# A change to a kernel

A Trainium2 kernel in raw Bass. Each change is traced through the code before it is run; then its result is given, and at the end why.

## The inputs

From the reference program:

~~~python
kernel_name = 'mk_decoder_preln_d4_seqx_r8_1f1ff6'
~~~

The reference program's inputs, by name, type and shape:

~~~text
x: float32 [8, 256, 128]
ctx_1024: float32 [8, 512, 128]
mask_BxSxS2_ik1: int32 [8, 256, 512]
mask_SxS2_ik0: int32 [256, 512]
L0_attn_wq: float32 [128, 1024]
L0_attn_wk_down: float32 [128, 64]
L0_attn_wv_down: float32 [128, 64]
L0_attn_wk_up: float32 [32, 128]
L0_attn_wv_up: float32 [32, 128]
L0_attn_wo: float32 [1024, 128]
L0_xattn_w_q: float32 [128, 128]
L0_xattn_w_k: float32 [128, 128]
L0_xattn_w_v: float32 [128, 128]
L0_xattn_w_o: float32 [128, 128]
L0_ffn_gate_w: float32 [16, 128]
L0_ffn_w1: float32 [16, 128, 512]
L0_ffn_w2: float32 [16, 512, 128]
L1_attn_Wq: float32 [8, 128, 16]
L1_attn_bq: float32 [8, 16]
L1_attn_Wk: float32 [8, 128, 16]
L1_attn_bk: float32 [8, 16]
L1_attn_Wv: float32 [8, 128, 16]
L1_attn_bv: float32 [8, 16]
L1_attn_Wc2q: float32 [8, 16, 8]
L1_attn_bc2q: float32 [8, 8]
L1_attn_Wo: float32 [128, 128]
L1_attn_bo: float32 [128]
L1_attn_g1: float32 [128]
L1_attn_beta1: float32 [128]
L1_attn_g2: float32 [128]
L1_attn_beta2: float32 [128]
L1_attn_W1: float32 [128, 512]
L1_attn_b1: float32 [512]
L1_attn_Wm: float32 [512, 8]
L1_attn_bm: float32 [8]
L1_attn_Wqo: float32 [8, 512]
L1_attn_bqo: float32 [512]
L1_attn_W2: float32 [512, 128]
L1_attn_b2: float32 [128]
L1_xattn_Wq: float32 [128, 128]
L1_xattn_bq: float32 [128]
L1_xattn_Wk: float32 [128, 128]
L1_xattn_bk: float32 [128]
L1_xattn_Wv: float32 [128, 128]
L1_xattn_bv: float32 [128]
L1_xattn_Wo: float32 [128, 128]
L1_xattn_bo: float32 [128]
L1_ffn_gate_query: float32 [16, 128]
L1_ffn_log_temp: float32 []
L1_ffn_w1: float32 [16, 128, 512]
L1_ffn_b1: float32 [16, 512]
L1_ffn_w2: float32 [16, 512, 128]
L1_ffn_b2: float32 [16, 128]
L2_attn_Wq: float32 [128, 1024]
L2_attn_Wkv: float32 [128, 512]
L2_attn_Wo: float32 [1024, 128]
L2_attn_bo: float32 [128]
L2_xattn_Wq: float32 [128, 128]
L2_xattn_bq: float32 [128]
L2_xattn_Wk: float32 [128, 128]
L2_xattn_bk: float32 [128]
L2_xattn_Wv: float32 [128, 128]
L2_xattn_bv: float32 [128]
L2_ffn_gate_w: float32 [8, 128]
L2_ffn_expert_gate: float32 [8, 352, 128]
L2_ffn_expert_up: float32 [8, 352, 128]
L2_ffn_expert_down: float32 [8, 128, 352]
L2_ffn_shared_gate: float32 [352, 128]
L2_ffn_shared_up: float32 [352, 128]
L2_ffn_shared_down: float32 [128, 352]
L3_attn_Wa: float32 [3072, 128]
L3_attn_Wout_w: float32 [128, 1024]
L3_attn_Wout_b: float32 [128]
L3_xattn_Wq: float32 [128, 128]
L3_xattn_bq: float32 [128]
L3_xattn_Wk: float32 [128, 128]
L3_xattn_bk: float32 [128]
L3_xattn_Wv: float32 [128, 128]
L3_xattn_bv: float32 [128]
L3_xattn_Wo: float32 [128, 128]
L3_xattn_bo: float32 [128]
L3_ffn_router_w: float32 [32, 128]
L3_ffn_router_b: float32 [32]
L3_ffn_weights1: float32 [32, 128, 32]
L3_ffn_bias1: float32 [32, 32]
L3_ffn_weights2: float32 [32, 32, 128]
L3_ffn_bias2: float32 [32, 128]
~~~

## The kernel

This version passes the check below. Parts that the changes do not touch are left out, as marked.

~~~python
import concourse.bass as bass
from concourse import mybir
from concourse.alu_op_type import AluOpType as ALU
from contextlib import ExitStack
import numpy as np
F32 = mybir.dt.float32
BF16 = mybir.dt.bfloat16
I32 = mybir.dt.int32
U32 = mybir.dt.uint32
ACT = mybir.ActivationFunctionType
AX = mybir.AxisListType.X
P = 128
B = 8
S = 256
QT = S // P
NT = B * QT
KX = 512
EPS = 1e-5
QUARTER = 4
MAX_ROW = 72
STACK = MAX_ROW + 3
M_LATER = 2
M1_AT = 1
RING = 8
BANK = 512
MASKED_FINITE = -1e9
MASKED = -1e30
class Step:
    def __init__(self, sem, per_pass):
        self.sem, self.per_pass = sem, per_pass
    def after(self, b, k):
        return b * self.per_pass + (k + 1)
def wait_step(eng, step, b, k):
    eng.wait_ge(step.sem, step.after(b, k))
class Semaphores:
    def __init__(self, nc, ctx, prefix):
        self.nc, self.ctx, self.prefix, self.used, self.steps = nc, ctx, prefix, [], []
    def __call__(self, name):
        self.used.append(self.ctx.enter_context(self.nc.semaphore(self.prefix + name)))
        return self.used[-1]
    def step(self, name, per_pass):
        self.steps.append(Step(self(name), per_pass))
        return self.steps[-1]
    def start(self, eng):
        for step in self.steps:
            eng.sem_inc(step.sem, 1)
    def clear(self):
        numbers = sorted(s.num for s in self.used)
        runs = []
        for n in numbers:
            if runs and runs[-1][1] == n:
                runs[-1][1] = n + 1
            else:
# ... lines 54 to 56 left out
            def _(sp):
                for first, end in runs:
                    sp.sem_clear(range(first, end))
def attention(nc, x_sb, const, w, cfg):
    H, hd, nkeys = cfg["heads"], cfg["hd"], cfg["nkeys"]
    causal, cross, rope = cfg.get("causal"), cfg.get("cross"), cfg.get("rope")
    masked, latent = cfg.get("masked"), cfg.get("latent")
    mask_each = cfg.get("mask_each")
    masked = masked or mask_each
    qk_bias, out_bias = cfg.get("qk_bias"), cfg.get("out_bias")
    scale = cfg["scale"]
# ... lines 68 to 72 left out
    small = hd < 32
    gh = 4 if small else hpc
    groups = H // gh
    hpu = 1 if nkeys == KX else 2
    units = H // hpu
    if causal:
# ... lines 79 to 84 left out
    with ExitStack() as ctx:
        sb = lambda n, s, d=F32: ctx.enter_context(nc.sbuf_tensor(cfg["name"] + n, s, d))
        ps = lambda n, s, d=F32: ctx.enter_context(nc.psum_tensor(cfg["name"] + n, s, d))
        sem = Semaphores(nc, ctx, cfg["name"])
        w_q = sb("w_q", [P, nqc * P])
        w_k = sb("w_k", [P, 64 if latent else nkc * P])
        w_v = sb("w_v", [P, 64 if latent else vcols])
        w_o = sb("w_o", [P, 1 if small else groups, P])
        if rope:
            w_qr = sb("w_qr", [P, nqc * P])
            w_kr = sb("w_kr", [P, nkc * P])
            cos_sin = sb("cos_sin", [P, 2, S])
            turned = sb("turned", [P, 2, 2, S])
        if latent:
            k_up = sb("k_up", [64, nkc, P])
            v_up = sb("v_up", [64, vcols])
            lat = sb("lat", [64, 2, S])
        if qk_bias:
            b_q = sb("b_q", [P, 1])
            b_k = sb("b_k", [P, 1])
            b_v = sb("b_v", [P, P])
        if out_bias:
            b_o = sb("b_o", [P, P])
        if masked:
            mask_q = sb("mask_q", [P, QT, KX], BF16)
            mask_k = sb("mask_k", [P, 2, nkt, S], BF16)
            mask_in = sb("mask_in", [P, 2 if mask_each else 1, 1024], I32)
        if mask_each:
            row_max = sb("row_max", [P, QT])
            some = sb("some", [P, QT])
            some_diag = sb("some_diag", [P, QT, P], BF16)
            some_row = sb("some_row", [P, S])
        stats = sb("stats", [P, QT, 6])
        mean_var = sb("mean_var", [P, QT, 2])
        rstd = sb("rstd", [P, QT])
        fill = sb("fill", [P, 1])
        xn = sb("xn", [P, QT, P])
        xT = sb("xT", [P, S])
        sources = sb("src", [P, 2 if small else 1, KX]) if cross else None
        def source(par):
            return sources[:, par if small else 0, :] if cross else xT[:]
        if small:
            whole = {"q": sb("q_whole", [P, S]), "k": sb("k_whole", [P, nkeys])}
            rest = {"q": sb("q_rest", [P, S]), "k": sb("k_rest", [P, nkeys])}
            parts = {"q": sb("q_parts", [P, 3, S], BF16), "k": sb("k_parts", [P, 3, nkeys], BF16)}
            q_dram = nc.dram_tensor(cfg["name"] + "q_dram", [5, P, S], BF16)
            k_dram = nc.dram_tensor(cfg["name"] + "k_dram", [3, P, nkeys], BF16)
            m_dram = nc.dram_tensor(cfg["name"] + "m_dram", [2, 3, H, S], BF16)
            one_rows = nc.dram_tensor(cfg["name"] + "one_rows", [H * nkeys], BF16)
            q_stack = sb("q_stack", [P, 2, H, S], BF16)
            k_stack = sb("k_stack", [P, 2, H, nkeys], BF16)
        else:
            qm = sb("qm", [P, 2, H, S])
            kT = sb("kT", [P, 2, nkc, nkeys])
        v = sb("v", [P, 2, nkt, H, 32]) if small else sb("v", [P, 2, nkt, vcols])
        mx = sb("mx", [P, QT, H])
        mrest = sb("mrest", [P, 2, QT, H])
        mparts = sb("mparts", [P, QT, 8, 16], BF16)
        m_rows = sb("m_rows", [P, 2, 2, S], BF16)
        p_ring = sb("p_ring", [P, RING, 2 * BANK])
        oT = sb("oT", [P, groups, S])
        if small:
            inverse = sb("inverse", [P, QT, H])
# ... lines 148 to 165 left out
        else:
            for c in range(nqc):
                items += [("q", c, "dve" if rope or mask_each else "act")]
        for c in range(nkc):
            items += [("k", c, "dve" if rope else "act")]
# ... lines 171 to 190 left out
        full = [sem.step(f"full_{st}_", max(1, stage.count(st))) for st in range(5)]
        took = {(who, st): sem.step(f"{who}_took_{st}_", max(1, sum(i[2] == who and stage[n] == st for n, i in enumerate(items))))
                for who in ("act", "dve") for st in range(5)}
        def item(kind, which=0):
            return [n for n, i in enumerate(items) if i[0] == kind][which]
        def made(eng, b, n):
            wait_step(eng, full[stage[n]], b, sum(stage[m] == stage[n] for m in range(n + 1)))
        def taken(eng, b, n):
            key = (items[n][2], stage[n])
            wait_step(eng, took[key], b, sum((items[m][2], stage[m]) == key for m in range(n + 1)))
        def took_sem(n):
            return took[items[n][2], stage[n]].sem
        src_loaded = sem.step("src_loaded", 16)
        ln_done = sem.step("ln_done", 3 * QT + 1)
# ... lines 205 to 242 left out
        def outputs(g, par):
            if small:
                return ps_o[:, 0, 1:2] if g == groups else ps_o[:, 0, g % 2:g % 2 + 1]
            return ps_o[:, (par * (groups + 1) + g) % 2]
        def two_back(eng, step, b):
            if not (isinstance(b, int) and b == 0):
                wait_step(eng, step, b - 1, 0)
        def order_by_parts():
# ... lines 251 to 260 left out
            for u in range(units + 4):
# ... lines 262 to 268 left out
                unread = []
                while g < groups and last_unit(g) + 2 <= u:
                    rear.append(("values", g))
                    unread.append(g)
                    g += 1
            both = []
            for i, (kind, k) in enumerate(rear):
                both.append((kind, k, -1 if kind in ("project", "add") else 0))
                if halves == 2 and i == M1_AT:
                    both.append(("item", item("m", 1), 0))
                places = max(1, len(rear) * 9 // 10)
                both += [(f[0], f[1], 1) for j, f in enumerate(front) if min(j * places // len(front), len(rear) - 1) == i]
            return both
        def order_by_slots():
            after_scores = {0: [("negate", 1, 0), ("ln", 0, 2)], 2: [("outputs", 3, -1)], 6: [("outputs", 0, 0)],
# ... lines 284 to 293 left out
            for u in range(units):
# ... lines 295 to 298 left out
                slots.append(("item", first[u, 1], 1))
                slots += at_end.get(u, [])
            return slots
        both = order_by_slots() if small else order_by_parts()
        furthest = 2 if small else 1
        rounds = (B - 1 - furthest) // 2
        order = [(k, off) for kind, k, off in both if kind == "item"]
        bank_of, before = {}, {}
        for pos, (n, off) in enumerate(order):
            bank_of[n] = pos % banks
            earlier = [q for q in range(pos) if q % banks == pos % banks]
            wrap = [q for q in range(len(order)) if q % banks == pos % banks]
            if earlier:
                before[n] = (order[earlier[-1]][0], off - order[earlier[-1]][1])
            else:
                before[n] = (order[wrap[-1]][0], off + 1 - order[wrap[-1]][1])
        def previous(n, b):
            last_n, back = before[n]
            steps = 0
            while isinstance(b, int) and not 0 <= b - back < B:
                last_n, back = before[last_n][0], back + before[last_n][1]
                steps += 1
                if steps > 2 * len(items):
                    return None, 0
            return last_n, back
        def passes(eng, emit):
            def straight(seq):
                for kind, k, off in both:
                    if 0 <= seq + off < B:
                        emit(kind, k, seq + off, (seq + off) % 2)
            for seq in range(-furthest, 1):
                straight(seq)
            with eng.Fori(0, rounds) as i:
                for c in (1, 2):
                    for kind, k, off in both:
                        emit(kind, k, i * 2 + (c + off), (c + off) % 2)
            for seq in range(2 * rounds + 1, B + 1):
                straight(seq)
        def split(eng, name, steps, b):
            x, r, part = whole[name], rest[name], parts[name]
            zero = const["zero"][:].broadcast_to(list(x.shape))
            eng.tensor_tensor(part[:, 0, :], x[:], zero, ALU.add).then_inc(steps.sem, 1)
            wait_step(eng, steps, b, 1)
            eng.tensor_tensor(r[:], x[:], part[:, 0, :], ALU.subtract).then_inc(steps.sem, 1)
            wait_step(eng, steps, b, 2)
            eng.tensor_tensor(part[:, 1, :], r[:], zero, ALU.add).then_inc(steps.sem, 1)
            wait_step(eng, steps, b, 3)
            eng.tensor_tensor(part[:, 2, :], r[:], part[:, 1, :], ALU.subtract).then_inc(steps.sem, 1)
        with nc.Block() as block:
            @block.sync
            def _(sp):
                sem.start(sp)
                for dst, s in loads:
                    sp.dma_start(dst, s).then_inc(weights, 16)
                if masked and not mask_each:
                    sp.dma_start(mask_in[:, 0, :], w["mask_q"]).then_inc(mask_loaded, 16)
                    sp.wait_ge(mask_made, 1)
                    sp.dma_start(mask_in[:, 0, :], w["mask_k"]).then_inc(mask_loaded, 16)
                if small:
                    sp.dma_start(one_rows[:].rearrange("(p k) -> p k", k=P), const["ones_bf"][0:H * nkeys // P, :]).then_inc(
                        ones_stored, 16)
# ... lines 360 to 364 left out
                def step(kind, k, b, par):
                    if kind == "ln" and cross:
                        back = 2 if small else 1
                        if not (isinstance(b, int) and b < back):
                            taken(sp, b - back, item("v", -1))
                        sp.dma_start(source(par), w["ctxT"][bass.ds(b, 1)].rearrange("a p k -> p (a k)")).then_inc(
# ... lines 371 to 375 left out
                    if kind == "split":
# ... lines 377 to 381 left out
                        sp.dma_start(k_dram[:].rearrange("i p k -> p i k"), parts["k"][:]).then_inc(k_stored.sem, 16)
                    if kind == "item" and small and items[k][0] == "m":
                        half = items[k][1]
                        heads = slice(H // halves * half, H // halves * (half + 1))
# ... lines 386 to 391 left out
                    if kind == "stack":
                        heads = slice(QUARTER * k, QUARTER * (k + 1))
                        if not (isinstance(b, int) and b < 2):
                            wait_step(sp, t_full, b - 2, QUARTER * (k + 1))
                        wait_step(sp, q_stored, b, 32)
# ... lines 397 to 442 left out
            def _(dve):
                dve.wait_ge(ready, n_ready)
                if out_bias or rope or qk_bias:
                    dve.wait_ge(weights, nloads)
                if masked and not mask_each:
                    dve.wait_ge(mask_loaded, 16)
                    dve.tensor_scalar(mask_q[:].rearrange("p a b -> p (a b)"), mask_in[:, 0, :], 0.0, MASKED,
                                      ALU.is_equal, ALU.mult).then_inc(mask_made, 1)
                    dve.wait_ge(mask_loaded, 32)
                    dve.tensor_scalar(mask_k[:, 0].rearrange("p a b -> p (a b)"), mask_in[:, 0, :], 0.0, MASKED,
                                      ALU.is_equal, ALU.mult).then_inc(mask_made, 1)
                def step(kind, k, b, par):
# ... lines 455 to 463 left out
                    if kind == "ln_rest":
# ... lines 465 to 469 left out
                        if mask_each:
                            wait_step(dve, masks_in, b, 16)
                            two_back(dve, t_full, b)
                            for m, dst in enumerate((mask_q[:], mask_k[:, par])):
                                dve.tensor_scalar(dst.rearrange("p a b -> p (a b)"), mask_in[:, m, :], 1.0, MASKED_FINITE,
                                                  ALU.is_equal, ALU.mult).then_inc(mask_steps.sem, 1)
                            wait_step(dve, mask_steps, b, 2)
                            dve.tensor_reduce(row_max[:], mask_q[:], AX, ALU.max).then_inc(mask_steps.sem, 1)
                            wait_step(dve, mask_steps, b, 3)
                            dve.tensor_scalar(some[:], row_max[:], 0.5 * MASKED_FINITE, None, ALU.is_gt).then_inc(mask_steps.sem, 1)
# ... lines 480 to 483 left out
                    if kind == "item" and items[k][2] == "dve":
# ... lines 485 to 487 left out
                        made(dve, b, n)
                        if kind == "q" and mask_each:
                            taken(dve, b, item("some"))
                            two_back(dve, t_full, b)
                            dve.scalar_tensor_tensor(qm[:, par, 0, :], bank[:, 0:S], b_q[:], some_row[:], ALU.add,
                                                     ALU.mult).then_inc(took_sem(n), 1)
                        elif kind in ("q", "k"):
                            if kind == "q" and a >= 2:
                                wait_step(dve, qm_done, b, 2 * (a - 1))
                            elif kind == "q":
                                wait_step(dve, k_turned, b, 0)
                            elif a >= 2:
                                wait_step(dve, k_turned, b, 2 * (a - 1))
                            else:
                                wait_step(dve, qm_done, b, 2 * (nqc - 1 + a))
                            dve.tensor_tensor(turned[:, n % 2], bank.rearrange("p (a s) -> p a s", a=2), cos_sin[:],
                                              ALU.mult).then_inc(took_sem(n), 1)
                        elif kind == "v":
                            two_back(dve, pv_done, b)
                            for t in range(nkt):
                                if not small:
                                    last = dve.tensor_tensor(v[:, par, t, :], bank[:, t * P:(t + 1) * P], b_v[:], ALU.add)
                                    continue
                                last = dve.tensor_tensor(v[:, par, t, :, 0:hd],
                                                         bank[:, t * P:(t + 1) * P].rearrange("p (h d) -> p h d", h=H),
                                                         b_v[:].rearrange("p (h d) -> p h d", h=H), ALU.add)
                            last.then_inc(took_sem(n), 1)
                        elif kind == "m":
                            if small:
                                wait_step(dve, m_stored[a], b, 0)
                            else:
                                two_back(dve, t_full, b)
                            dve.tensor_copy(m_rows[:, a, 0 if small else par, :], bank.bitcast(BF16)[:, 0:S]).then_inc(took_sem(n), 1)
                        elif kind == "norm":
                            blocks = bank.rearrange("p (h c) -> p h c", c=32)
                            dve.reciprocal(inverse[:, a, :], blocks[:, :, hd]).then_inc(inverted.sem, 1)
                            wait_step(dve, inverted, b, a + 1)
                            if a == 0:
                                wait_step(dve, full[3], b, 0)
                            dve.tensor_tensor(heads_out[:, a], blocks[:, :, 0:hd],
                                              inverse[:, a, :].rearrange("p (h c) -> p h c", c=1).broadcast_to([P, H, hd]),
                                              ALU.mult).then_inc(took_sem(n), 1)
                        else:
                            h, qt = a
                            if n <= first_s + 1:
                                wait_step(dve, m_steps, b, 0)
                            if qt is not None:
                                dve.tensor_reduce(mx[:, qt, h:h + 1], bank, AX, ALU.max).then_inc(took_sem(n), 1)
                            elif causal:
                                dve.tensor_reduce(mx[:, 0, h:h + 1], bank[:, 0:P], AX, ALU.max)
                                dve.tensor_reduce(mx[:, 1, h:h + 1], bank[:, S:2 * S], AX, ALU.max).then_inc(
                                    took_sem(n), 1)
                            else:
                                dve.tensor_reduce(mx[:, :, h], bank.rearrange("p (q k) -> p q k", q=QT), AX,
                                                  ALU.max).then_inc(took_sem(n), 1)
                    if kind == "negate":
                        half = k
                        hs = slice(H // halves * half, H // halves * (half + 1))
                        taken(dve, b, item("m", half) - 1)
                        if half == 0:
                            wait_step(dve, full[2], b, 0)
                        else:
                            made(dve, b, item("m", 0))
                        dve.tensor_scalar(mparts[:, :, 0, hs], mx[:, :, hs], -1.0, None, ALU.mult).then_inc(m_steps.sem, 1)
                        wait_step(dve, m_steps, b, 5 * half + 1)
                        dve.scalar_tensor_tensor(mrest[:, 0, :, hs], mx[:, :, hs], -1.0, mparts[:, :, 0, hs], ALU.mult,
                                                 ALU.subtract).then_inc(m_steps.sem, 1)
                        wait_step(dve, m_steps, b, 5 * half + 2)
                        dve.tensor_copy(mparts[:, :, 1, hs], mrest[:, 0, :, hs]).then_inc(m_steps.sem, 1)
                        wait_step(dve, m_steps, b, 5 * half + 3)
                        dve.tensor_tensor(mrest[:, 1, :, hs], mrest[:, 0, :, hs], mparts[:, :, 1, hs], ALU.subtract).then_inc(m_steps.sem, 1)
                        wait_step(dve, m_steps, b, 5 * half + 4)
                        dve.tensor_copy(mparts[:, :, 2, hs], mrest[:, 1, :, hs]).then_inc(m_steps.sem, 1)
                    if kind == "outputs" and not small:
                        g, o = k, outputs(k, par)
                        wait_step(dve, pv_done, b, g + 1)
                        dve.reciprocal(sums[:, g % 2, :], o[:, 1, :]).then_inc(sum_steps.sem, 1)
# ... lines 565 to 581 left out
            def _(act):
                act.wait_ge(ready, n_ready)
                act.wait_ge(weights, nloads)
                def step(kind, k, b, par):
                    if kind == "item" and items[k][2] == "act":
                        n, it = k, items[k]
                        kind, a = it[0], it[1]
                        bank = ps_ring[:, bank_of[n], :]
                        made(act, b, n)
                        if kind == "x":
                            act.activation(xT[:], bank[:, 0:S], ACT.Copy).then_inc(took_sem(n), 1)
                        elif kind == "some":
                            act.activation(some_row[:], bank[:, 0:S], ACT.Copy).then_inc(took_sem(n), 1)
                        elif kind == "headsT":
                            wait_step(act, y_full, b, 0)
                            act.activation(headsT[:], bank[:, 0:S], ACT.Copy).then_inc(took_sem(n), 1)
                        elif kind == "lat":
                            act.activation(lat[:], bank[0:64, :].rearrange("p (a s) -> p a s", a=2),
                                           ACT.Copy).then_inc(took_sem(n), 1)
                        elif kind == "q8":
                            wait_step(act, q_split, b, 0)
                            if qk_bias:
                                act.activation(whole["q"][:], bank[:, 0:S], ACT.Identity, bias=b_q[:]).then_inc(
                                    took_sem(n), 1)
                            else:
                                act.activation(whole["q"][:], bank[:, 0:S], ACT.Copy).then_inc(took_sem(n), 1)
                        elif kind == "q":
                            if a == 0:
                                two_back(act, t_full, b)
                            if hpc == 1:
                                last = act.activation(qm[:, par, a, :], bank[:, 0:S], ACT.Copy)
                            else:
                                for j in range(2):
                                    r = slice(64 * j, 64 * j + 64)
                                    last = act.activation(qm[r, par, cfg["pairs"][a][j], :], bank[r, 0:S], ACT.Copy)
                            last.then_inc(took_sem(n), 1)
                        elif kind == "k":
                            if small:
                                wait_step(act, k_split, b, 0)
                            elif a == 0 and mask_each:
                                two_back(act, t_full, b)
                            k_out = whole["k"][:] if small else kT[:, par, a, :]
                            if qk_bias:
                                act.activation(k_out, bank[:, 0:nkeys], ACT.Identity, bias=b_k[:]).then_inc(
                                    took_sem(n), 1)
                            else:
                                act.activation(k_out, bank[:, 0:nkeys], ACT.Copy).then_inc(took_sem(n), 1)
                        elif kind == "v":
                            if a == 0:
                                two_back(act, pv_done, b)
                            if small:
                                act.activation(v[:, par, :, :, 0:hd], bank.rearrange("p (t h d) -> p t h d", t=nkt, h=H),
                                               ACT.Copy).then_inc(took_sem(n), 1)
                            else:
                                act.activation(v[:, par].rearrange("p t c -> p (t c)")[:, a * BANK:(a + 1) * BANK], bank,
                                               ACT.Copy).then_inc(took_sem(n), 1)
                    if kind == "scores":
                        u = k
# ... lines 640 to 646 left out
                        act.activation(pr, pt, ACT.Exp, scale=scale).then_inc(exp_done.sem, 1)
                    if kind == "outputs" and small:
                        wait_step(act, pv_done, b, k + 1)
                        if k == 0:
# ... lines 651 to 654 left out
            def _(pe):
                pe.wait_ge(ready, n_ready)
                pe.wait_ge(weights, nloads)
                if masked and not mask_each:
                    pe.wait_ge(mask_made, 2)
                def step(kind, k, b, par):
                    if kind == "item":
                        n, it = k, items[k]
                        kind, a = it[0], it[1]
                        last_n, back = previous(n, b)
                        if last_n is not None:
                            taken(pe, b - back, last_n)
                        bank = ps_ring[:, bank_of[n], :]
                        if kind == "x":
                            wait_step(pe, ln_done, b, 3 * QT + 1)
                            for t in range(QT):
                                last = pe.transpose(bank[:, t * P:(t + 1) * P], xn[:, t, :], const["ident"][:])
                        elif kind == "some":
                            wait_step(pe, mask_steps, b, mask_steps.per_pass)
                            for t in range(QT):
                                last = pe.matmul(bank[:, t * P:(t + 1) * P], const["ones_bf"][:], some_diag[:, t, :],
                                                 start=True, stop=True)
                        elif kind == "norm":
                            wait_step(pe, o_done, b, groups)
                            for g in range(groups):
                                last = pe.transpose(bank[:, g * P:(g + 1) * P], oT[:, g, a * P:(a + 1) * P], const["ident"][:])
                        elif kind == "headsT":
                            taken(pe, b, item("norm", 1))
                            for t in range(QT):
                                last = pe.transpose(bank[:, t * P:(t + 1) * P], heads_out[:, t].rearrange("p h d -> p (h d)"),
                                                    const["ident"][:])
                        elif kind == "lat":
                            taken(pe, b, item("x"))
                            pe.matmul(bank[0:64, 0:S], w_k[:], xT[:], start=True, stop=True)
                            last = pe.matmul(bank[0:64, S:2 * S], w_v[:], xT[:], start=True, stop=True)
                        elif kind in ("q", "q8"):
                            taken(pe, b, item("x"))
                            a = a or 0
                            last = pe.matmul(bank[:, 0:S], w_q[:, a * P:(a + 1) * P], xT[:], start=True, stop=True)
                            if rope:
                                last = pe.matmul(bank[:, S:2 * S], w_qr[:, a * P:(a + 1) * P], xT[:], start=True, stop=True)
                        elif kind == "k":
                            if cross:
                                wait_step(pe, src_loaded, b, 16)
# ... lines 699 to 701 left out
                            else:
                                last = pe.matmul(bank[:, 0:nkeys], w_k[:, a * P:(a + 1) * P], source(par), start=True, stop=True)
                                if rope:
                                    last = pe.matmul(bank[:, S:2 * S], w_kr[:, a * P:(a + 1) * P], source(par), start=True,
                                                     stop=True)
                        elif kind == "v":
                            width = min(BANK, vcols)
                            for j in range(BANK // width):
                                col = a * BANK + j * width
                                t, c0 = col // vcols, col % vcols
                                out = bank[:, j * width:(j + 1) * width]
                                if latent:
                                    last = pe.matmul(out, lat[:, 1, t * P:(t + 1) * P], v_up[:, c0:c0 + width], start=True,
                                                     stop=True)
                                else:
                                    last = pe.matmul(out, source(par)[:, t * P:(t + 1) * P], w_v[:, c0:c0 + width], start=True,
                                                     stop=True)
                        elif kind == "m":
                            wait_step(pe, m_steps, b, 5 * (a + 1))
                            for t in range(QT):
                                last = pe.transpose(bank.bitcast(BF16)[:, t * P:(t + 1) * P],
                                                    mparts[:, t, :, :].rearrange("p a h -> p (a h)"), const["ident_bf"][:])
                        else:
                            h, qt = a
                            if n == first_s:
                                late = [m for m in range(n) if items[m][2] == "act" and stage[m] == 1] if not small else []
                                if late:
                                    taken(pe, b, late[-1])
                                if rope:
                                    wait_step(pe, k_turned, b, 2 * nkc)
                                    wait_step(pe, qm_done, b, H)
                            if small and h % QUARTER == 0 and qt == 0:
                                wait_step(pe, stacked[h // QUARTER], b, 6 * 16)
                            queries = q_stack[0:MAX_ROW, par, h, :] if small else qm[:, par, h, :]
                            keys = k_stack[0:MAX_ROW, par, h, :] if small else kT[:, par, cfg["kchunk"](h), :]
                            for t in ([qt] if qt is not None else range(QT)):
                                seen_keys = P * (t + 1) if causal else nkeys
                                out = bank[:, 0:seen_keys] if qt is not None else bank[:, S * t:S * t + seen_keys]
                                last = pe.matmul(out, queries[:, t * P:(t + 1) * P], keys[:, 0:seen_keys], start=True,
                                                 stop=not masked)
                                if masked:
                                    last = pe.matmul(out, const["ident_bf"][:], mask_q[:, t, :], start=False, stop=True)
                                if causal:
                                    last = pe.matmul(out[:, seen_keys - P:seen_keys], const["ident_bf"][:],
                                                     const["causal_q"][:], start=False, stop=True, skip_group_check=True)
                        last.then_inc(full[stage[n]].sem, 1)
                    if kind == "scores":
                        u = k
                        if u % (units // halves) == 0:
                            half = u // (units // halves)
                            if small and isinstance(b, int) and b == 0 and u == 0:
                                pe.wait_ge(ones_in, 6 * 16)
                            if small:
                                wait_step(pe, m_stacked[half], b, 16)
                            else:
                                taken(pe, b, item("m", half))
                        if u >= 2:
                            wait_step(pe, exp_done, b, u - 1)
                        else:
                            wait_step(pe, exp_done, b, 0)
                        for j in range(hpu):
                            h = u * hpu + j
                            for col, t, q0, nq in pieces:
                                out = ps_t[:, u % 2, j * hcols + col:j * hcols + col + nq]
                                queries = q_stack[0:STACK, par, h, :] if small else qm[:, par, h, :]
                                keys = k_stack[0:STACK, par, h, :] if small else kT[:, par, cfg["kchunk"](h), :]
                                last = pe.matmul(out, keys[:, t * P:(t + 1) * P], queries[:, q0:q0 + nq], start=True,
                                          stop=small and not masked)
                                diag = causal
                                if not small:
                                    last = pe.matmul(out, const["max_rows"][:, h, :], m_rows[:, half_of(h), par, q0:q0 + nq],
                                                     start=False, stop=not masked)
                                if masked:
                                    last = pe.matmul(out, const["ident_bf"][:], mask_k[:, par if mask_each else 0, t, q0:q0 + nq], start=False, stop=True)
                                if diag:
# ... lines 777 to 779 left out
                    if kind == "values":
                        g = k
                        wait_step(pe, exp_done, b, last_unit(g) + 1)
                        if small:
                            if g == 1:
                                wait_step(pe, x_done, b, 0)
                            elif g >= 2:
                                wait_step(pe, o_done, b, g - 1)
                        elif g == 1:
                            wait_step(pe, x_done, b, 0)
                        else:
                            wait_step(pe, o_done, b, max(0, g - 1))
                        for i, (col, t, q0, nq) in enumerate(pieces):
                            for j in range(gh):
# ... lines 794 to 802 left out
                                last = pe.matmul(outputs(g, par)[rows, 0, q0:q0 + nq], val, prob, start=(i == 0),
                                                 stop=(i == len(pieces) - 1), skip_group_check=True)
                        if not small:
                            for i, (col, t, q0, nq) in enumerate(pieces):
                                for j in range(gh):
# ... lines 808 to 833 left out
def normalize_all(nc, x_sb, xn, xT, const, name, to_dram=None):
    with ExitStack() as ctx:
        sb = lambda n, s, d=F32: ctx.enter_context(nc.sbuf_tensor(name + n, s, d))
# ... lines 837 to 840 left out
        if xT is not None:
            ps_x = ctx.enter_context(nc.psum_tensor(name + "ps_x", [P, 4, BANK], F32))
# ... lines 843 to 846 left out
            def _(dve):
                for t in range(NT):
                    dve.bn_stats(stats[:, t, :], x_sb[:, t, :]).then_inc(stat_steps, 1)
                for t in range(NT):
                    dve.wait_ge(stat_steps, t + 1)
                    dve.bn_aggr(mean_var[:, t, :], stats[:, t, :]).then_inc(stat_steps, 1)
                dve.wait_ge(stat_steps, 2 * NT)
                dve.tensor_scalar(mean_var[:, :, 1], mean_var[:, :, 1], EPS, None, ALU.add).then_inc(stat_steps, 1)
                dve.wait_ge(powered, 1)
                for t in range(NT):
                    dve.tensor_scalar(xn[:, t, :], x_sb[:, t, :], mean_var[:, t, 0:1], rstd[:, t:t + 1], ALU.subtract,
                                      ALU.mult).then_inc(normed, 1)
            @block.gpsimd
            def _(pool):
                pool.wait_ge(stat_steps, 2 * NT + 1)
                pool.tensor_tensor(rstd[:], mean_var[:, :, 1], const["minus_half"][:], ALU.pow).then_inc(powered, 1)
            @block.tensor
            def _(pe):
                for t in range(NT if xT is not None else 0):
                    pe.wait_ge(normed, t + 1)
                    pe.transpose(ps_x[:, t // 4, (t % 4) * P:(t % 4 + 1) * P], xn[:, t, :], const["ident"][:]).then_inc(
                        turned, 1)
            @block.scalar
            def _(act):
                for c in range(4 if xT is not None else 0):
                    act.wait_ge(turned, 4 * (c + 1))
                    act.activation(xT[:, c * BANK:(c + 1) * BANK], ps_x[:, c, :], ACT.Copy).then_inc(copied, 1)
            @block.sync
            def _(sp):
                sem.start(sp)
                if to_dram is not None:
                    for what, dst in to_dram:
                        if what == "xn":
                            sp.wait_ge(normed, NT)
                        s = xn if what == "xn" else x_sb
                        sp.dma_start(dst.rearrange("(t p) d -> p t d", p=P), s[:]).then_inc(stored, 16)
                    sp.wait_ge(stored, 16 * len(to_dram))
        sem.clear()
def ffn_argmax_experts(nc, x_sb, const, w, cfg):
    E, HID = 32, 32
    CH = E * HID // P
    EC = P // HID
    NB = NT * P // BANK
    TB = BANK // P
    with ExitStack() as ctx:
        sb = lambda n, s, d=F32: ctx.enter_context(nc.sbuf_tensor(cfg["name"] + n, s, d))
# ... lines 893 to 910 left out
        ps = ctx.enter_context(nc.psum_tensor(cfg["name"] + "ps", [P, 8, BANK], F32))
# ... lines 912 to 919 left out
        LOADED = 16 * len(loads)
        with nc.Block() as block:
            @block.sync
            def _(sp):
                sem.start(sp)
                for dst, s in loads:
                    sp.dma_start(dst, s).then_inc(loaded, 16)
            @block.gpsimd
            def _(pool):
                pool.memset(ohTb[:], 0.0)
                pool.memset(ohT[:], 0.0).then_inc(zeroed, 1)
# ... lines 931 to 1012 left out
def ffn_dense_experts(nc, x_sb, const, w, cfg):
    E, HID = 8, 352
    parts = [(0, P), (P, P), (2 * P, HID - 2 * P)]
    NB = NT * P // BANK
    TB = BANK // P
    U = E + 1
    with ExitStack() as ctx:
        sb = lambda n, s, d=F32: ctx.enter_context(nc.sbuf_tensor(cfg["name"] + n, s, d))
# ... lines 1021 to 1039 left out
        comb_dram = nc.dram_tensor(cfg["name"] + "comb_dram", (NT, E, P), F32, kind="Internal").ap()
        ps = ctx.enter_context(nc.psum_tensor(cfg["name"] + "ps", [P, 8, BANK], F32))
# ... lines 1042 to 1051 left out
        LOADED = 16 * len(loads)
# ... lines 1053 to 1070 left out
                def hidden_products(dve, blk, u):
                    for i, (c0, n) in enumerate(parts):
                        k = 3 * u + i
                        wait_step(dve, g_out, blk, k + 1)
                        wait_step(dve, u_full, blk, k + 1)
                        if i == 0:
                            wait_step(dve, y_full, blk, max(0, u - 1))
                        dve.tensor_tensor(hid[0:n, u % 2, i, :], gated[0:n, k % 2, :], ps[0:n, 2 + k % 2, :], ALU.mult).then_inc(
                            h_out.sem, 1)
                link = [0]
                def chain(ins):
                    link[0] += 1
                    ins.then_inc(route, 1)
                    dve.wait_ge(route, link[0])
                def spread(a):
                    return a.rearrange("p (t a) -> p t a", a=1).broadcast_to([P, NT, E])
# ... lines 1087 to 1154 left out
                def down(blk, u):
                    wait_step(pe, h_out, blk, 3 * u + 3)
                    if u == 0:
                        wait_step(pe, y_out, blk, 0)
                    for i, (c0, n) in enumerate(parts):
                        last = pe.matmul(ps[:, 6, :], w_d[0:n, u, i, :], hid[0:n, u % 2, i, :], start=(u == 0 and i == 0),
                                         stop=(u == U - 1 and i == 2))
                    last.then_inc(y_full.sem, 1)
# ... lines 1163 to 1184 left out
def ffn_capacity_experts(nc, x_sb, const, w, cfg):
    E, HID = 16, 512
    CAP = int(1.25 * NT * P / E)
    HC = HID // P
    PLACES = E * CAP
    HALF = CAP // 2
    PT = PLACES // P
    with ExitStack() as ctx:
        sb = lambda n, s, d=F32: ctx.enter_context(nc.sbuf_tensor(cfg["name"] + n, s, d))
# ... lines 1194 to 1200 left out
        small = sb("small", [P, 6, NT])
# ... lines 1202 to 1213 left out
        slot_dram = nc.dram_tensor(cfg["name"] + "slot_dram", (PLACES, P), F32, kind="Internal").ap()
        y_dram = nc.dram_tensor(cfg["name"] + "y_dram", (PLACES, P), F32, kind="Internal").ap()
        ps = ctx.enter_context(nc.psum_tensor(cfg["name"] + "ps", [P, 8, BANK], F32))
# ... lines 1217 to 1262 left out
                def chain(ins):
                    link[0] += 1
                    ins.then_inc(route, 1)
                    dve.wait_ge(route, link[0])
                def spread(a):
                    return a.rearrange("p (t a) -> p t a", a=1).broadcast_to([P, NT, E])
                def by_expert(a):
                    return a.rearrange("p (a e) -> p a e", a=1).broadcast_to([P, NT, E])
# ... lines 1271 to 1365 left out
def ffn_choosing_experts(nc, x_sb, const, w, cfg):
    E, HID, CAP, ROUNDS = 16, 512, int(S * 2.0 / 16), 6
    HC = HID // P
    BQ = P // CAP
    J = B // BQ
    ROWS = J * P
    with ExitStack() as ctx:
        sb = lambda n, s, d=F32: ctx.enter_context(nc.sbuf_tensor(cfg["name"] + n, s, d))
# ... lines 1374 to 1376 left out
        xn_dram = nc.dram_tensor(cfg["name"] + "xn_dram", (NT * P, P), F32, kind="Internal").ap()
        sum_dram = nc.dram_tensor(cfg["name"] + "sum_dram", (NT * P, P), F32, kind="Internal").ap()
# ... lines 1379 to 1402 left out
        ps = ctx.enter_context(nc.psum_tensor(cfg["name"] + "ps", [P, 8, BANK], F32))
# ... lines 1404 to 1449 left out
                def spread(a):
                    return a.rearrange("p (t a) -> p t a", a=1).broadcast_to([P, QT * B, E])
# ... lines 1452 to 1583 left out
def attention_fidelity(nc, x_sb, y_all, const, w, name):
    H, HD, NQ = 8, 16, 8
    ratio, eps_cos = 0.5, 1e-8
    QROWS = H * NQ
    with ExitStack() as ctx:
        sb = lambda n, s, d=F32: ctx.enter_context(nc.sbuf_tensor(name + n, s, d))
# ... lines 1590 to 1611 left out
        mx, negm = sb("mx", [P, H, QT]), sb("negm", [P, H, QT])
# ... lines 1613 to 1616 left out
        ps = ctx.enter_context(nc.psum_tensor(name + "ps", [P, 8, BANK], F32))
# ... lines 1618 to 1622 left out
        masked = sem.step("masked", 2 * H)
# ... lines 1624 to 1634 left out
        LOADED = 16 * len(loads)
        with nc.Block() as block:
            @block.sync
            def _(sp):
                sem.start(sp)
                for dst, s in loads:
                    sp.dma_start(dst, s).then_inc(loaded, 16)
            @block.gpsimd
            def _(pool):
# ... lines 1644 to 1647 left out
                with pool.Fori(0, B) as b:
# ... lines 1649 to 1656 left out
                    for h in range(H):
                        pool.tensor_tensor(cqm[:, h, :], cqT[:], const["rows_of_8"][:, h:h + 1].broadcast_to([P, S]),
                                           ALU.mult).then_inc(masked.sem, 1)
                        pool.tensor_tensor(qm[:, h, :], qT[:], const["rows_of_16"][:, h:h + 1].broadcast_to([P, S]),
                                           ALU.mult).then_inc(masked.sem, 1)
            @block.vector
            def _(dve):
                dve.wait_ge(ready, 4)
                dve.wait_ge(loaded, LOADED)
                with dve.Fori(0, B) as b:
# ... lines 1667 to 1712 left out
                    def weights(h):
                        s = h % 2
                        wait_step(dve, sin_done, b, h + 1)
                        flat = lambda a: a.rearrange("p t k -> p (t k)")
                        dve.scalar_tensor_tensor(flat(fid[:, s]), flat(sine[:, s]), 0.1, flat(fid[:, s]), ALU.mult,
                                                 ALU.mult).then_inc(u_done.sem, 1)
                        wait_step(dve, u_done, b, h + 1)
                        wait_step(dve, mix_done, b, h + 1)
                        dve.tensor_tensor(z[:, h], fid[:, s], mixed[:, s], ALU.add).then_inc(z_done.sem, 1)
                        wait_step(dve, z_done, b, h + 1)
                        dve.tensor_reduce(mx[:, h, :], z[:, h], AX, ALU.max).then_inc(mx_done.sem, 1)
                    for h in range(H + 1):
                        if h < H:
# ... lines 1726 to 1728 left out
                    wait_step(dve, mx_done, b, H)
                    dve.tensor_scalar(negm[:], mx[:], -ratio, None, ALU.mult).then_inc(neg_done.sem, 1)
                    for h in range(H):
                        wait_step(dve, p_turned, b, h + 1)
# ... lines 1733 to 1775 left out
            def _(pe):
                pe.wait_ge(ready, 4)
                pe.wait_ge(loaded, LOADED)
                with pe.Fori(0, B) as b:
# ... lines 1780 to 1803 left out
                    for h in range(H):
                        s = h % 2
                        wait_step(pe, mix_done, b, max(0, h - 1))
                        wait_step(pe, masked, b, 2 * h + 2)
                        for t in range(QT):
                            pe.matmul(ps[:, 5 + s, t * P:(t + 1) * P], const["pick_row"][:, t * H + h, :], rkT[:], start=True,
# ... lines 1810 to 1816 left out
                    def values(g):
                        wait_step(pe, p_out, b, 4 * g + 4)
                        for t in range(QT):
                            for j in range(4):
                                last = pe.matmul(ps[32 * j:32 * j + 32, 7 - g, 0:S], v[:, t, 4 * g + j, :], probT[:, 4 * g + j, t, :],
                                                 start=(t == 0), stop=(t == QT - 1), skip_group_check=True)
                        last.then_inc(o_full.sem, 1)
# ... lines 1824 to 1842 left out
def fidelity_tail(nc, x_sb, y_all, const, w, name):
    FF, NQ = 512, 8
    FC, NB = FF // P, NT * P // BANK
    TB = BANK // P
    with ExitStack() as ctx:
        sb = lambda n, s, d=F32: ctx.enter_context(nc.sbuf_tensor(name + n, s, d))
# ... lines 1849 to 1864 left out
        ps = ctx.enter_context(nc.psum_tensor(name + "ps", [P, 8, BANK], F32))
# ... lines 1866 to 1873 left out
        LOADED = 16 * len(loads)
        ROUND = 1.5 * 2.0 ** 23
        with nc.Block() as block:
            @block.sync
            def _(sp):
                sem.start(sp)
                for dst, s in loads:
                    sp.dma_start(dst, s).then_inc(loaded, 16)
            @block.vector
            def _(dve):
                def row(i, n=NT):
                    return rows[:, i:i + 1, :].broadcast_to([P, n, P])
# ... lines 1886 to 1968 left out
            def _(dve):
                dve.tensor_tensor(n1[:], n1[:], rows[:, 2:3, :].broadcast_to([P, NT, P]), ALU.mult).then_inc(added, 1)
                dve.wait_ge(added, 1)
                dve.tensor_tensor(n1[:], n1[:], rows[:, 3:4, :].broadcast_to([P, NT, P]), ALU.add).then_inc(added, 1)
                dve.wait_ge(added, 2)
                dve.tensor_tensor(x_sb[:], x_sb[:], n1[:], ALU.add).then_inc(added, 1)
        sem.clear()
def attention_fidelity_layer(nc, x_sb, const, w, cfg):
    with nc.sbuf_tensor(cfg["name"] + "y_all", [P, NT, P], F32) as y_all:
        attention_fidelity(nc, x_sb, y_all, const, w, cfg["name"])
        fidelity_tail(nc, x_sb, y_all, const, w, cfg["name"] + "tail_")
def load_constants(nc, ctx, x_sb, x, const_in):
    const = {n: ctx.enter_context(nc.sbuf_tensor("const_" + n, list(a.shape), BF16 if n in BF16_CONSTS else F32))
             for n, a in const_in.items()}
    with ExitStack() as own:
        sem = Semaphores(nc, own, "start_")
        loaded, rounded = sem("loaded"), sem("rounded")
        wide = {n: own.enter_context(nc.sbuf_tensor("wide_" + n, list(const_in[n].shape), F32)) for n in BF16_CONSTS}
        with nc.Block() as block:
            @block.sync
            def _(sp):
                sp.dma_start(x_sb[:], x.rearrange("b (t p) d -> p (b t) d", p=P)).then_inc(loaded, 16)
                for n, a in const_in.items():
                    sp.dma_start(wide[n][:] if n in wide else const[n][:], a).then_inc(loaded, 16)
            @block.vector
            def _(dve):
                dve.wait_ge(loaded, 16 * (1 + len(const_in)))
                for n in BF16_CONSTS:
                    dve.tensor_copy(const[n][:], wide[n][:]).then_inc(rounded, 1)
        sem.clear()
    return const
def decoder(nc, x, out, const_in, layers):
    steps = {"L0f": ffn_capacity_experts, "L1f": ffn_choosing_experts, "L2f": ffn_dense_experts, "L3f": ffn_argmax_experts,
             "L1a": attention_fidelity_layer}
    with ExitStack() as ctx:
        x_sb = ctx.enter_context(nc.sbuf_tensor("x_sb", [P, NT, P], F32))
        const = load_constants(nc, ctx, x_sb, x, const_in)
        pool_dma = lambda n: ctx.enter_context(nc.semaphore(n))
# ... lines 2007 to 2011 left out
        with nc.semaphore("stored") as stored, nc.Block() as block:
            @block.sync
            def _(sp):
                sp.dma_start(out.rearrange("b (t p) d -> p (b t) d", p=P), x_sb[:]).then_inc(stored, 16)
                sp.wait_ge(stored, 16)
ORDER = ["L0a", "L0x", "L0f", "L1a", "L1x", "L1f", "L2a", "L2x", "L2f", "L3a", "L3x", "L3f"]
# ... lines 2018 to 2047 left out
def rope_table():
    d=64
    inv=(1.0/10000.0**(np.arange(0,d,2,dtype=np.float32)/d)).astype(np.float32)
    f=np.outer(np.arange(256,dtype=np.float32),inv).astype(np.float32)
    f=np.concatenate([f,f],1)
    cos,sin=np.cos(f).T.astype(np.float32),np.sin(f).T.astype(np.float32)
    sgn=np.where(np.arange(64)<32,-1,1).astype(np.float32)[:,None]
    t=np.stack([cos,sin*sgn],1)
    return np.concatenate([t,t],0)
BF16_CONSTS=('ident_bf','max_rows','causal_q','causal_k','expert_rows','before','ones_bf')
A=np.ascontiguousarray
def col(a): return A(np.reshape(a,(-1,1)))
def row(a): return A(np.reshape(a,(1,-1)))
def rows_o(wo_in_out,H,hd):
    if hd==8:
        return A(wo_in_out.reshape(128,1,128))
    return A(wo_in_out.reshape(-1,128,128).transpose(1,0,2))
def layouts(I):
    D={}
    W={}
# ... lines 2068 to 2072 left out
    T=lambda a:A(np.asarray(a).T)
# ... lines 2074 to 2130 left out
ATTENTIONS={
# ... lines 2132 to 2139 left out
def kernel(**inputs):
# ... lines 2141 to 2144 left out
    def dram(name, a):
        arrays[name] = np.ascontiguousarray(a)
        return nc.dram_tensor(name, arrays[name].shape, mybir.dt.from_np(arrays[name].dtype), kind="ExternalInput").ap()
# ... lines 2148 to 2155 left out
    out = nc.dram_tensor("out", (B, S, P), F32, kind="ExternalOutput").ap()
# ... lines 2157 to 2160 left out
~~~

## The check

Each version is built for the chip and then run in the instruction-level simulator with its race detector on. The run must end, and the outputs must be finite and agree with the reference within bounds. A version can fail by a data race, a semaphore race, a deadlock, NaN or inf, wrong values, a read of memory that it has not written, or a refusal by the build. The simulator fills memory that was never written with NaN and refuses most reads of bytes that still belong to an earlier tile.

## Change 1, to the kernel above

~~~diff
--- before.py
+++ after.py
@@ -326,6 +326,10 @@
                 for kind, k, off in both:
                     if 0 <= seq + off < B:
                         emit(kind, k, seq + off, (seq + off) % 2)
+            if masked and small:
+                for seq in range(-furthest, B + 1):
+                    straight(seq)
+                return
             for seq in range(-furthest, 1):
                 straight(seq)
             with eng.Fori(0, rounds) as i:
@@ -531,7 +535,10 @@
                             h, qt = a
                             if n <= first_s + 1:
                                 wait_step(dve, m_steps, b, 0)
-                            if qt is not None:
+                            if masked and small:
+                                dve.tensor_tensor_reduce(bank, bank, mask_q[:, qt, :], 1.0, 2 * MASKED, ALU.add, ALU.max,
+                                                         accum_out=mx[:, qt, h:h + 1]).then_inc(took_sem(n), 1)
+                            elif qt is not None:
                                 dve.tensor_reduce(mx[:, qt, h:h + 1], bank, AX, ALU.max).then_inc(took_sem(n), 1)
                             elif causal:
                                 dve.tensor_reduce(mx[:, 0, h:h + 1], bank[:, 0:P], AX, ALU.max)
@@ -738,8 +745,8 @@
                                 seen_keys = P * (t + 1) if causal else nkeys
                                 out = bank[:, 0:seen_keys] if qt is not None else bank[:, S * t:S * t + seen_keys]
                                 last = pe.matmul(out, queries[:, t * P:(t + 1) * P], keys[:, 0:seen_keys], start=True,
-                                                 stop=not masked)
-                                if masked:
+                                                 stop=small or not masked)
+                                if masked and not small:
                                     last = pe.matmul(out, const["ident_bf"][:], mask_q[:, t, :], start=False, stop=True)
                                 if causal:
                                     last = pe.matmul(out[:, seen_keys - P:seen_keys], const["ident_bf"][:],
~~~

### Trace

1. The diff has three hunks.
 - `passes`: when `masked and small`, every engine emits `range(-furthest, B + 1)` straight and returns, with no `Fori`. No buffer changes.
 - The dve score item: when `masked and small`, `tensor_tensor_reduce` reads and rewrites the ring `bank`, reads `mask_q[:, qt, :]` and writes `mx[:, qt, h:h + 1]`. It increments `took_sem(n)` once.
 - The pe score item: the query-key matmul gets `stop=small or not masked`, and the `ident_bf` by `mask_q` matmul is skipped when `small`.

2. Are the trips the same in the unrolled form? For small, `furthest = 2` and `rounds = (8 - 1 - 2) // 2 = 2`. The former walk is seq -2, -1, 0, then the loop with `i*2 + c` = 1, 2, 3, 4, then `range(5, 9)` = 5 to 8. The new walk is -2 to 8. In the first trip, seq -2, only entries with offset 2 give b = 0. In a middle trip, seq 3, offsets -1, 0, 1 and 2 give b = 2, 3, 4 and 5. In the last trip, seq 8, only offset -1 gives b = 7. Each pass b is emitted once per entry, in the former order. Parity `(seq + off) % 2` equals the loop's `(c + off) % 2`, since `i * 2` is even.

3. Does an integer b take a different branch with a weaker wait? `two_back` skips only at b == 0. At b = 0 there is no earlier pass to wait for. The `stack` guard skips only at `b < 2`, and for b = 3 it waits on `t_full` of pass 1. `previous(n, b)` with an integer walks back only while `b - back` lies outside 0 to 7. For interior passes it returns the direct predecessor, as the symbolic form does. The wait `pe.wait_ge(ones_in, 6 * 16)` applies at b == 0 and u == 0, and scores of b = 0 already came from a straight trip. Semaphore targets are still `b * per_pass + k + 1`. Because the early return sits inside `passes` and depends only on configuration values, it is the same for every engine that calls it. The callers' closing lines are left out; the printed steps show no dependence on a loop. The hunk closes.

4. Which shapes meet in the new instruction? `mask_q` is `[P, QT, KX]`, so `mask_q[:, qt, :]` is [128, 512]. A ring bank holds `BANK = 512` fp32, used as the item's `bank`. The mask row width is KX for every masked configuration, and the former mask matmul wrote `out` with that full row, so `seen_keys` had to be 512. Could `qt` be None, making the index wrong? The stack wait on pe is gated by `small and h % QUARTER == 0 and qt == 0`. With None it would never fire for a small layer, and the former branch order also shows per-qt items. The item construction is left out, so this rests on those printed uses. The accumulator target is [128, 1].

5. Are the operands legal? The output is fp32 into PSUM by VectorE, a 4-byte dtype, which the Trainium skill's PSUM page permits. One tensor input is in PSUM and the other, bf16, in SBUF, so the limit of one PSUM tensor input is kept. There are not two SBUF tensor inputs, so the quadrant hang does not arise, and all operands start at partition 0. The argument order is scale 1.0, initial value `2 * MASKED`, op0 add, op1 max. The builder's signature is not printed; the values fit that reading, and `-2e30` is finite in fp32.

6. Has `mask_q` landed when dve reads it? The vector engine writes it itself, and the skill warns that program order alone does not make a same-engine read-after-write safe. The first `tensor_scalar` increments `mask_made` to 1. Then `sp.wait_ge(mask_made, 1)` precedes the second mask DMA, which raises `mask_loaded` from 16 to 32, and `dve.wait_ge(mask_loaded, 32)` stands before any step. Completion of the `mask_q` write is therefore ordered before every score item. `mask_k` is still read only on pe, behind `pe.wait_ge(mask_made, 2)`. For a non-`mask_each` layer nothing rewrites `mask_q`. A small `mask_each` layer likely does not occur in this design.

7. Does writing `bank` in place race with pe? Before the reduce, `made(dve, b, n)` waits for the last matmul's increment on `full`. That last matmul is now the query-key product, and `last.then_inc(full[stage[n]].sem, 1)` attaches to it. The next user of the bank runs `taken(pe, b - back, last_n)` before writing, and that waits for the new instruction's `took_sem(n)` increment. A read became a read and write, but both are inside the same interval. Neighbouring score items use other banks of the ring while pe fills ahead. Each element is read before it is rewritten within one streaming instruction, at 1:1 positions.

8. Does the rewritten bank disturb written bits? VectorE writes do not change them, and the next matmul on the bank uses `start=True`, or is a transpose that overwrites. No later matmul accumulates onto the score bank in a small masked layer unless causal, where the mask width of 512 would not fit anyway. With `stop=True` the group is closed before dve reads `bank`, as required by a group check.

9. Is `mx` ordered? `negate` waits `taken(dve, b, item("m", half) - 1)`, which counts this instruction's increment. The overwrite in the next pass sits behind `wait_step(dve, m_steps, b, 0)` at `n <= first_s + 1`, and that demands all m steps of pass b - 1. The skill says an accumulator output is a main instruction plus an accumulator read. Could the increment fire before `mx` is written? It is attached through the builder's single returned instruction, so it stands for the whole operation.

10. Are the values equal? Formerly PSUM held the score plus 1.0 times bf16(-1e30), in fp32. Now dve adds the same bf16 value in fp32 and takes the maximum. For an unmasked key the addend is 0. For a row wholly masked the maximum is about -1e30, above the initial -2e30, as before. The transposed scores still add `mask_k` by matmul with `stop=small and not masked` unchanged, so the exponent sees the same mask.

11. Do other layers change? Small without mask gives `stop=True` before and after. Masked without small gives `stop=False` and keeps the mask matmul. SBUF and PSUM do not grow.

12. No fault is found. The riskiest new access is the dve read of its own `mask_q`, closed by `dve.wait_ge(mask_loaded, 32)` through `sp.wait_ge(mask_made, 1)`. Next is the in-place bank write, closed by `taken(pe, b - back, last_n)`. What remains is whether the builder and simulator accept the fused reduce in this form. The forecast is a pass.

Verdict before the run: it passes the check (chance of passing: 75 in 100).

### Result

The version passed the check. It also gave the right result on a Trainium2 chip.

## Why change 1 passed

A near version failed with a data race:

~~~text
RaceCondition: Single-core race (core 0)
WRITE(L3x_unseen) without proper synchronization with prior op WRITE(L3x_unseen) which is DVE instruction #4159, but this WRITE is only synchronized with DVE instructions through #4157.
[cut]
~~~

From that version to this one:

~~~diff
--- before.py
+++ after.py
@@ -115,6 +115,4 @@
             some_diag = sb("some_diag", [P, QT, P], BF16)
             some_row = sb("some_row", [P, S])
-        if masked and small:
-            unseen = sb("unseen", [P, KX], BF16)
         stats = sb("stats", [P, QT, 6])
         mean_var = sb("mean_var", [P, QT, 2])
@@ -329,4 +327,8 @@
                     if 0 <= seq + off < B:
                         emit(kind, k, seq + off, (seq + off) % 2)
+            if masked and small:
+                for seq in range(-furthest, B + 1):
+                    straight(seq)
+                return
             for seq in range(-furthest, 1):
                 straight(seq)
@@ -535,5 +537,5 @@
                                 wait_step(dve, m_steps, b, 0)
                             if masked and small:
-                                dve.tensor_tensor_reduce(unseen[:], bank, mask_q[:, qt, :], 1.0, 2 * MASKED, ALU.add, ALU.max,
+                                dve.tensor_tensor_reduce(bank, bank, mask_q[:, qt, :], 1.0, 2 * MASKED, ALU.add, ALU.max,
                                                          accum_out=mx[:, qt, h:h + 1]).then_inc(took_sem(n), 1)
                             elif qt is not None:
~~~

The fused `tensor_tensor_reduce` must write a full elementwise result as well as `mx`, and the place for that result is where the change could most easily break. Here it goes into `bank`, the item's own slot in the PSUM ring.

Before pe refills that slot it runs `taken(pe, b - back, last_n)`, which waits for the reduce's `took_sem(n)` increment. Before the next vector write there, `made(dve, b, n)` waits for pe's `full` increment. Two vector writes to one bank are therefore linked through pe, and neighbouring score items write different banks.

The near version wrote every item's result to the single buffer `unseen[:]`. Its waits covered the banks and nothing covered `unseen`. The message shows this: a `WRITE(L3x_unseen)` follows the write of DVE instruction #4159 while synchronised only through #4157. These are likely consecutive score reductions.

The deciding rule comes from the message: the detector requires a wait or an explicit drain between two writes of the same bytes even on the vector queue. A VectorE output in PSUM is legal because it is fp32, and `bank` is the only PSUM tensor input, by the PSUM page. The printed lines do not show that the unrolled walk was needed for this race.

The trace in hindsight. The forecast was right. Step 7 decided it: `made` before the in-place write and `taken` before the refill close the bank. 

Step 12 put the `mask_q` read first and the bank write second; the near run shows that the destination of the elementwise result was the sharper risk.

Step 4 rested on left-out item construction for `qt`. Step 5 rested on an unprinted signature. Step 6 inferred that no small `mask_each` layer occurs, and step 9 guessed that the one increment covers the accumulator write. The clean build, simulation and chip run settle the operand form and the values, and no race was reported on `mx`. The simulator pass alone settles nothing about timing on the chip.

To carry over. When a plain reduction becomes a fused one with an elementwise output, find where that output goes and which wait separates successive writes there. A shared scratch buffer needs its own ordering unless existing waits already cover its successive writes, while a ring slot may inherit it from the producer and consumer waits.
